# A change to a kernel

A Trainium2 kernel in raw Bass. Each change is traced through the code before it is run; then its result is given, and at the end why.

## The inputs

From the reference program:

~~~python
kernel_name = 'mk_gnn_preln_d4_gnn_r16_1abbb4'
~~~

The reference program's inputs, by name, type and shape:

~~~text
x: float32 [3125, 128]
src: int32 [100000]
dst: int32 [100000]
edge_attr_64: float32 [100000, 64]
edge_weight: float32 [100000]
L0_gnn_W: float32 [3, 128, 128]
L0_gnn_a_src: float32 [3, 128]
L0_gnn_a_dst: float32 [3, 128]
L0_gnn_b: float32 [3, 128]
L1_gnn_mW1: float32 [320, 128]
L1_gnn_mb1: float32 [128]
L1_gnn_mW2: float32 [128, 128]
L1_gnn_mb2: float32 [128]
L1_gnn_mW3: float32 [128, 128]
L1_gnn_mb3: float32 [128]
L1_gnn_uW1: float32 [256, 128]
L1_gnn_ub1: float32 [128]
L1_gnn_uW2: float32 [128, 128]
L1_gnn_ub2: float32 [128]
L1_gnn_gamma: float32 [128]
L1_gnn_beta: float32 [128]
L2_gnn_Wl0: float32 [128, 128]
L2_gnn_bl0: float32 [128]
L2_gnn_Wr0: float32 [128, 128]
L2_gnn_br0: float32 [128]
L2_gnn_att0: float32 [4, 32]
L2_gnn_bias0: float32 [128]
L2_gnn_g0: float32 [128]
L2_gnn_b0: float32 [128]
L2_gnn_Wl1: float32 [128, 128]
L2_gnn_bl1: float32 [128]
L2_gnn_Wr1: float32 [128, 128]
L2_gnn_br1: float32 [128]
L2_gnn_att1: float32 [4, 32]
L2_gnn_bias1: float32 [128]
L2_gnn_g1: float32 [128]
L2_gnn_b1: float32 [128]
L3_gnn_W1: float32 [128, 128]
L3_gnn_b1: float32 [128]
L3_gnn_g1: float32 [128]
L3_gnn_be1: float32 [128]
L3_gnn_W2: float32 [128, 128]
L3_gnn_b2: float32 [128]
L3_gnn_g2: float32 [128]
L3_gnn_be2: float32 [128]
~~~

## The kernel

This version passes the check below. Parts that the changes do not touch are left out, as marked.

~~~python
import concourse.bass as bass
from concourse import mybir
from contextlib import ExitStack, contextmanager
F32 = mybir.dt.float32
I32 = mybir.dt.int32
BF16 = mybir.dt.bfloat16
ALU = mybir.AluOpType
ACT = mybir.ActivationFunctionType
AX = mybir.AxisListType
N = 3125
E = 100000
D = 128
P = 128
BN = 128
NB = (N + BN - 1) // BN
NODES = NB * BN
REST = N - (NB - 1) * BN
CELLS = NB
TG = 4
GE = TG * P
NG = (E + NB * (GE - 1)) // GE
SLOTS = NG * GE
ET = 784
# ... lines 24 to 29 left out
SC_T = 8
RING = 8
HEADS = 4
HD = D // HEADS
EPS = 1e-5
PARTS = 3
BIG = float(2 ** 100)
OUTSIDE = -1048576.0
COLUMNS = NG * TG
COLUMN_PARTS = [min(P, COLUMNS - n) for n in range(0, COLUMNS, P)]
# ... lines 40 to 52 left out
    def sb(name, shape, dt=F32):
        return ctx.enter_context(nc.sbuf_tensor(f"{name}_{nc.next_id()}", shape, dt))
# ... lines 55 to 59 left out
    def step(ins):
        count[0] += 1
        ins.then_inc(sem, 1)
        eng.wait_ge(sem, count[0])
        return count[0]
    return step
def wait(eng, sem, value):
    if not isinstance(value, int) or value > 0:
        eng.wait_ge(sem, value)
def group_at(i, r):
    return i + r // RING, r % RING
def pipeline(nc, eng, c, depth, step):
    def blocks(g, n):
        if c is None:
            return [None] * n
        _, values = nc.values_load_multi_w_load_instructions(
            c.gblk[0:1, bass.ds(g, n)], engines=[eng.engine], min_val=0, max_val=NB - 1,
            skip_runtime_bounds_check_because="the sort counts the blocks that end before a group, NB - 1 at most")
        return values
    def plain(s, b, at):
        return [(*divmod(s + d, RING), b[s + d - at]) if 0 <= s + d < NG else None for d in range(depth)]
    b = blocks(0, depth)
    for s in range(1 - depth, 1):
        step(plain(s, b, 0))
    turns = (NG - depth) // RING
    with eng.Fori(0, turns) as i:
        b = blocks(RING * i + 1, RING + depth - 1)
        for j in range(1, RING + 1):
            step([(*group_at(i, j + d), b[j - 1 + d]) for d in range(depth)])
    last = RING * turns + 1
    b = blocks(last, NG - last)
    for s in range(last, NG):
        step(plain(s, b, last))
def sort_edges(nc, c, src, dst, w, ea, recs):
    with ExitStack() as ctx:
        sb, pb = buffers(nc, ctx)
# ... lines 96 to 98 left out
        before = sb("before", [CELLS, ET + 1, NB])
# ... lines 100 to 110 left out
        sb, pb = buffers(nc, ctx)
# ... lines 112 to 227 left out
def scatter_records(nc, c, ea, recs, vals, meta, iota32, before, base, gend):
    BATCHES = ET // SC_T
    with ExitStack() as ctx:
        sb, pb = buffers(nc, ctx)
        hot = [sb(f"hot{k}", [P, SC_T, 2, 32], BF16) for k in range(2)]
        hott = [sb(f"hott{k}", [64, SC_T * P], BF16) for k in range(2)]
# ... lines 234 to 243 left out
        prior = [sb(f"prior{k}", [P, SC_T]) for k in range(2)]
        recb = [sb(f"recb{k}", [P, SC_T, REC]) for k in range(2)]
        idxb = [sb(f"idxb{k}", [P, SC_T], I32) for k in range(2)]
# ... lines 247 to 253 left out
        with phase(nc, "consts", "hot_ready", "turned", "hott_out", "same_ready", "prior_ready", "ranked", "owned", "prior_out",
# ... lines 255 to 258 left out
            with nc.Block() as block:
                @block.sync
                def _(sp):
                    def load(i, k, last):
                        n = 2 * i + k
                        sp.wait_ge(scattered[k], i * (16 * SC_T))
                        at = bass.ds(n * SC_T, SC_T)
                        sp.dma_start(recb[k][0:112, :, 0:EF], head[0:112, at, :]).then_inc(ea_in[k], 16)
                        sp.dma_start(recb[k][112:P - 1, :, 0:EF], head[112:P - 1, at, :]).then_inc(ea_in[k], 16)
                        if last:
                            sp.dma_start(recb[k][P - 1:P, :, 0:EF], tail[:, at, :]).then_inc(ea_in[k], 16)
# ... lines 270 to 402 left out
def load_meta(nc, c, recs):
    parts = COLUMN_PARTS
    with ExitStack() as ctx:
        sb, pb = buffers(nc, ctx)
# ... lines 407 to 409 left out
        with phase(nc, "rows_in0", "rows_in1", "picked", "turned", "src_out", "dst_out", "consts") as \
                (in0, in1, picked, turned, src_out, dst_out, consts):
            rows_in = (in0, in1)
            with nc.Block() as block:
# ... lines 414 to 432 left out
                def _(act):
                    for n, rows in enumerate(parts):
# ... lines 435 to 438 left out
                        act.activation(wcols, ps[n % 2][:, 2, 0:rows], ACT.Copy).then_inc(src_out, 1)
# ... lines 440 to 464 left out
        sb, pb = buffers(nc, ctx)
# ... lines 466 to 469 left out
        at = sb("at", [P, PAIRS])
# ... lines 471 to 477 left out
        firsts = nc.dram_tensor(f"firsts_{nc.next_id()}", (NB * CELLS + 1, 1), I32, kind="Internal").ap()
# ... lines 479 to 546 left out
def spread_pairs(nc, c):
    with ExitStack() as ctx:
        sb, pb = buffers(nc, ctx)
        pick = [sb(f"pick{k}", [P, len(COLUMN_PARTS), 512]) for k in range(2)]
        mine = sb("mine", [P, len(COLUMN_PARTS)])
# ... lines 552 to 594 left out
def dense_tiles(nc, c, counts, weights):
    BATCHES = PAIRS // PB
    with ExitStack() as ctx:
        sb, pb = buffers(nc, ctx)
# ... lines 599 to 609 left out
        with phase(nc, "consts", "hots", "hot_ready", "opened", "paired", "cleared", "copied", "begun",
# ... lines 611 to 613 left out
            with nc.Block() as block:
                @block.gpsimd
                def _(g):
# ... lines 617 to 621 left out
                    g.memset(half[:, :], BIG / 2).then_inc(consts, 1)
# ... lines 623 to 625 left out
                    with g.Fori(0, NB) as b:
                        for r in range(CELLS // RUN):
                            g.wait_ge(logged[r], b + 1)
                            g.wait_ge(logs_out[r], b * 16)
                            g.sem_inc(begun, 1)
                            g.tensor_tensor(none[r][:, :, :], logs[r][:, :, :], far[r][:, :, :], ALU.subtract).then_inc(masked[r], 1)
                @block.vector
                def _(ve):
                    ve.wait_ge(consts, 6)
                    def heat(n, k):
                        ve.wait_ge(paired, (n - 1) * PB)
                        at = bass.ds(n * PB, PB)
                        for m in range(5):
                            value = c.pair[:, m, at].rearrange("p (a j) -> p a j", j=2).unsqueeze(2).to_broadcast([P, PB // 2, P, 2])
                            if m < 2:
                                ve.tensor_tensor(hot[k][:, m, :, :, :], iotan[:, :, :].unsqueeze(1).to_broadcast([P, PB // 2, P, 2]), value, ALU.is_equal).then_inc(hots, 1)
                            else:
                                if m == 2:
                                    ve.wait_ge(hots, 2 * n + 2)
                                ins = ve.tensor_tensor(hot[k][:, m, :, :, :], hot[k][:, 1, :, :, :], value, ALU.mult)
                        ins.then_inc(hot_ready, 1)
                    for n in range(2):
                        at = slice(n * PB, (n + 1) * PB)
                        for m in range(5):
                            value = c.pair[:, m, at].rearrange("p (a j) -> p a j", j=2).unsqueeze(2).to_broadcast([P, PB // 2, P, 2])
                            if m < 2:
                                ve.tensor_tensor(hot[n][:, m, :, :, :], iotan[:, :, :].unsqueeze(1).to_broadcast([P, PB // 2, P, 2]), value, ALU.is_equal).then_inc(hots, 1)
                            else:
                                if m == 2:
                                    ve.wait_ge(hots, 2 * n + 2)
# ... lines 656 to 661 left out
                def _(pe):
# ... lines 663 to 669 left out
                    with pe.Fori(0, BATCHES // 2) as i:
                        for k in range(2):
                            n = 2 * i + k
                            _, turn = nc.values_load_multi_w_load_instructions(
                                c.turn[0:1, bass.ds(n * PB, PB)], engines=[pe.engine], min_val=0, max_val=2 * SLOT - 2,
                                skip_runtime_bounds_check_because="the place of a cell among two runs")
# ... lines 676 to 679 left out
                            pe.sem_inc(begun, 1)
# ... lines 681 to 690 left out
                def _(act):
                    act.wait_ge(consts, 6)
                    act.wait_ge(opened, 1)
                    def clear(r, k, at):
                        act.activation(ps[:, k * SLOT:k * SLOT + RUN, :].rearrange("p q f -> p (q f)"),
                                       band[:, at, :, :].rearrange("p q a f -> p (q a f)"), ACT.Copy).then_inc(cleared, 1)
# ... lines 697 to 700 left out
                    def row(b, parity):
                        for r in range(CELLS // RUN):
# ... lines 703 to 708 left out
                            act.activation(both[r][:, :, :, :].rearrange("p q a f -> p (q a f)"),
                                           ps[:, k * SLOT:k * SLOT + RUN, :].rearrange("p q f -> p (q f)"), ACT.Copy).then_inc(copied, 1)
# ... lines 711 to 735 left out
def normalise(nc, c, x, out, relu=True, scale=None, shift=None, add_to=None, elu=False):
    with ExitStack() as ctx:
        sb, pb = buffers(nc, ctx)
# ... lines 739 to 745 left out
        rows = sb("ln_rows", [BN, 2, D])
        with phase(nc, "v", "rows_in", "var_ready", "std_ready", "coef_ready", "normed", "exped", "pre") as \
# ... lines 748 to 751 left out
            with nc.Block() as block:
                @block.sync
                def _(sp):
                    if not plain:
                        sp.dma_start(rows[:, 0, :], scale.partition_broadcast(BN)).then_inc(rows_in, 16)
                        sp.dma_start(rows[:, 1, :], shift.partition_broadcast(BN)).then_inc(rows_in, 16)
# ... lines 758 to 770 left out
                def _(ve):
# ... lines 772 to 784 left out
                    if not plain:
                        ve.wait_ge(rows_in, 32)
# ... lines 787 to 802 left out
def linear(nc, c, terms, width, out, addend=None, func=None, table=None, table_cols=None, row_scale=None):
    with ExitStack() as ctx:
        sb, pb = buffers(nc, ctx)
# ... lines 806 to 809 left out
        with phase(nc, "turned", "turned_out", "summed", "added", "applied", "stored") as \
                (turned, turned_out, summed, added, applied, stored):
            with nc.Block() as block:
# ... lines 813 to 842 left out
                def _(ve):
                    for b in range(NB):
# ... lines 845 to 847 left out
                        elif row_scale is not None:
                            ins = ve.tensor_scalar(out[:, b, 0:width], po[b % 2][:, 0:width], row_scale(b), None, ALU.mult)
# ... lines 850 to 852 left out
                @block.sync
                def _(sp):
                    if table is not None:
                        sp.wait_ge(added, NB)
# ... lines 857 to 867 stand in the diff
                                 in_offset=bass.IndirectOffsetOnAxis(ap=idxb[r][:, k:k + 1], axis=0)) \
                .then_inc(rows_in[r], 16)
    for r in range(RING):
        gather(0, r)
    with g.Fori(1, NG // RING) as i:
        for r in range(RING):
            gather(i, r)
    for r in range(NG % RING):
        gather(NG // RING, r)
def next_idx(act, c, idxb, idx_ready, rows_in, i, r):
    act.wait_ge(rows_in[r], (i + 1) * (16 * TG))
    act.activation(idxb[r][:, :], c.idx[:, bass.ds(RING * i + r + RING, 1), :], ACT.Copy).then_inc(idx_ready, 1)
def first_idx(act, c, idxb, idx_ready):
    for r in range(RING):
        act.activation(idxb[r][:, :], c.idx[:, r, :], ACT.Copy).then_inc(idx_ready, 1)
# ... lines 883 to 887 left out
def one_hot(ve, c, out, g, weight=None):
# ... lines 889 to 897 left out
def gat_pass(nc, c, counts):
# ... lines 899 to 904 left out
    with ExitStack() as ctx:
        sb, pb = buffers(nc, ctx)
# ... lines 907 to 914 left out
        ps_acc = [pb(f"ps_acc{k}", [P, 512]) for k in range(2)]
        width = lambda g: min(TURN, NB - g * TURN)
        with phase(nc, "logs_in0", "logs_in1", "told", "srow_a", "srow_v", "d8_ready", "bent_ready", "y_ready", "top_ready", "low_ready",
# ... lines 918 to 927 left out
            with nc.Block() as block:
                @block.sync
                def _(sp):
                    for b in range(NB):
                        wait(sp, top_ready, b - 1)
                        sp.dma_start(logs[b % 2][:, :], counts[b * P:(b + 1) * P, :]).then_inc(logs_in[b % 2], 16)
                @block.tensor
                def _(pe):
# ... lines 936 to 944 left out
                    def add_up(n):
                        b, g = divmod(n, GROUPS)
                        wait_out(pe, n)
                        if g == 0:
                            wait(pe, acc_done, b - 1)
# ... lines 950 to 973 left out
                def _(act):
                    for g in range(0, GROUPS, 2):
                        act.wait_ge(told, g + 1)
                        act.activation(srow[:, g * TURN * P:(g * TURN + width(g)) * P],
                                       ps_t[g % 4][:, 0:width(g), :].rearrange("p t f -> p (t f)"), ACT.Copy).then_inc(srow_a, 1)
# ... lines 979 to 985 left out
                    def weigh(b):
                        act.wait_ge(low_ready, b + 1)
                        act.activation(y[b % SPAN][:, :], y[b % SPAN][:, :], ACT.Exp, bias=low[b % 2][:, 0:1],
                                       accum_out=c.acc[:, b, D:D + 1]).then_inc(exped, 1)
# ... lines 990 to 992 left out
                    for b in range(NB):
                        for g in range(0, GROUPS, 2):
                            move(act, b * GROUPS + g, lambda to, of: act.activation(to, of, ACT.Copy)).then_inc(out_a, 1)
# ... lines 996 to 1000 left out
                def _(ve):
                    ve.tensor_scalar(d8[:, :], c.rows[:, :, D + 1], 1 - SLOPE, None, ALU.mult).then_inc(d8_ready, 1)
# ... lines 1003 to 1012 left out
                    def score(b):
# ... lines 1014 to 1020 left out
                        ve.tensor_scalar(low[b % 2][:, :], top[b % 2][:, :], -1.0, None, ALU.mult).then_inc(low_ready, 1)
                    def keep(b):
                        ve.wait_ge(summed, (b + 1) * GROUPS)
                        ve.tensor_copy(c.acc[:, b, 0:D], ps_acc[b % 2][:, 0:D]).then_inc(acc_done, 1)
# ... lines 1025 to 1040 left out
        sb, pb = buffers(nc, ctx)
# ... lines 1042 to 1070 left out
        sb, pb = buffers(nc, ctx)
# ... lines 1072 to 1118 left out
def load_rows(nc, pairs):
    with phase(nc, "loaded") as (loaded,):
        with nc.Block() as block:
            @block.sync
            def _(sp):
                for dst, src in pairs:
                    sp.dma_start(dst, src).then_inc(loaded, 16)
                sp.wait_ge(loaded, 16 * len(pairs))
MA = D + 2
def mlp_pass(nc, c, table, recs, w1, b1, w2, b2, hots, hotts):
    with ExitStack() as ctx:
        sb, pb = buffers(nc, ctx)
        rows = [sb(f"rows{r}", [P, TG, D]) for r in range(RING)]
        feat = [sb(f"feat{r}", [P, TG, EF]) for r in range(RING)]
        idxb = [sb(f"idxb{r}", [P, TG], I32) for r in range(RING)]
        hot = [sb(f"hot{r}", [P, TG, BN]) for r in range(RING)]
        dist = sb("dist", [BN, GE])
        hott = [sb(f"hott{k}", [BN, GE], BF16) for k in range(4)]
# ... lines 1137 to 1148 left out
        ps_acc = [pb(f"ps_acc{k}", [BN, 512]) for k in range(2)]
        rv = recs.rearrange("(g k p) f -> p g k f", p=P, k=TG)
        with phase(nc, "idx_ready", "in0", "in1", "in2", "in3", "in4", "in5", "in6", "in7", "feat0", "feat1", "feat2", "feat3", "feat4", "feat5", "feat6", "feat7", "w_in", "ones_set",
                   "hot_ready", "tgt_ready", "dist_ready", "hott_ready", "featt_ready", "featt_out",
                   "sum1", "gelu1", "sum2", "biased", "wcol", "gelu2", "agg_done", "acc_done", "begun",
                   "hst0", "hst1", "hst2", "hst3", "hst4", "hst5", "hst6", "hst7", "tst0", "tst1", "tst2", "tst3") as \
                (idx_ready, in0, in1, in2, in3, in4, in5, in6, in7, feat0, feat1, feat2, feat3, feat4, feat5, feat6, feat7, w_in, ones_set,
                 hot_ready, tgt_ready, dist_ready, hott_ready, featt_ready, featt_out,
                 sum1, gelu1, sum2, biased, wcol, gelu2, agg_done, acc_done, begun,
                 hst0, hst1, hst2, hst3, hst4, hst5, hst6, hst7, tst0, tst1, tst2, tst3):
            hot_stored, hott_stored = (hst0, hst1, hst2, hst3, hst4, hst5, hst6, hst7), (tst0, tst1, tst2, tst3)
            rows_in, feat_in = (in0, in1, in2, in3, in4, in5, in6, in7), (feat0, feat1, feat2, feat3, feat4, feat5, feat6, feat7)
# ... lines 1161 to 1167 stand in the diff
                    sp.dma_start(w2s[:, :], w2).then_inc(w_in, 16)
                    with nc.allow_non_contiguous_dma("one column"):
                        sp.dma_start(b1c[:, :], b1.rearrange("(f a) -> f a", a=1)).then_inc(w_in, 16)
                    sp.dma_start(b2r[:, 0, :], b2.partition_broadcast(P)).then_inc(w_in, 16)
                    def load(i, r):
                        wait(sp, featt_ready, RING * i + r - RING + 1)
                        sp.dma_start(feat[r][:, :, :], rv[:, bass.ds(RING * i + r, 1), :, 0:EF] if not isinstance(i, int)
                                     else rv[:, RING * i + r, :, 0:EF]).then_inc(feat_in[r], 16)
                    def store(i, r):
                        n = RING * i + r
                        at = bass.ds(n, 1)
                        sp.wait_ge(hot_ready, n + 1)
                        sp.sem_inc(begun, 1)
                        sp.dma_start(hots[:, at, :].rearrange("p o f -> p (o f)"), hot[r][:, :, :].rearrange("p q n -> p (q n)")) \
                            .then_inc(hot_stored[r], 16)
                        sp.wait_ge(hott_ready, n + 1)
                        sp.sem_inc(begun, 1)
                        sp.dma_start(hotts[:, at, :].rearrange("p o f -> p (o f)"), hott[r % 4][:, :]).then_inc(hott_stored[r % 4], 16)
# ... lines 1186 to 1202 left out
                def _(pe):
                    pe.wait_ge(w_in, 64)
                    pe.wait_ge(ones_set, 2)
                    def step(stages):
                        last, mid, first = stages
                        if last:
                            i, r, _ = last
                            g, k = RING * i + r, r % 2
                            pe.wait_ge(gelu1, g + 1)
                            wait(pe, biased, g - 1)
                            for q in range(TG):
                                ins = pe.matmul(ps_2[k][:, q, :], g1[k][:, q * P:(q + 1) * P], w2s[:, :],
                                                start=True, stop=True)
                            ins.then_inc(sum2, 1)
                        if mid:
                            i, r, b = mid
                            mg, mk = RING * i + r, r % 2
                            pe.wait_ge(hott_ready, mg + 1)
                            wait(pe, gelu1, mg - 1)
                            for m in range(PARTS):
                                pe.matmul(ps_1[mk][:, :], c.mine[:, bass.ds(b, 1), m, :].rearrange("p a f -> p (a f)"),
                                          hott[r % 4][:, :], start=m == 0, stop=False)
                            pe.wait_ge(featt_out, mg + 1)
                            pe.matmul(ps_1[mk][:, :], w1c[:, :], featt[mk][:, :], start=False, stop=False)
                            pe.wait_ge(rows_in[r], (i + 1) * (16 * TG))
                            for q in range(TG):
                                ins = pe.matmul(ps_1[mk][:, q * P:(q + 1) * P], rows[r][:, q, :], c.ident[:, :],
                                                is_transpose=True, start=False, stop=q == TG - 1)
                            ins.then_inc(sum1, 1)
                        if first:
                            i, r, _ = first
                            fg = RING * i + r
                            wait(pe, dist_ready, fg)
                            spread_targets(pe, c, ps_tgt, fg).then_inc(tgt_ready, 1)
                            pe.wait_ge(feat_in[r], (i + 1) * 16)
                            wait(pe, featt_out, fg)
                            pe.sem_inc(begun, 1)
                            for q in range(TG):
                                ins = pe.transpose(ps_featt[0:EF, q * P:(q + 1) * P], feat[r][:, q, :], c.ident[:, :])
                            ins.then_inc(featt_ready, 1)
                        if last:
                            i, r, _ = last
                            pe.wait_ge(gelu2, g + 1)
                            pe.wait_ge(wcol, g + 1)
                            wait(pe, acc_done, g - 1)
                            for q in range(TG):
                                ins = pe.matmul(ps_acc[k][:, 0:MA], hot[r][:, q, :], g2[k][:, q, :],
                                                start=q == 0, stop=q == TG - 1)
                            ins.then_inc(agg_done, 1)
                    pipeline(nc, pe, c, 3, step)
                @block.vector
                def _(ve):
# ... lines 1255 to 1257 left out
                    def step(stages):
                        last, _, first = stages
                        if last:
                            i, r, b = last
                            g, k = RING * i + r, r % 2
                            wait(ve, agg_done, g - 1)
                            ve.tensor_scalar(g2[k][:, :, D + 1], c.wgt[:, bass.ds(g, 1), :], 1.0, None, ALU.mult) \
                                .then_inc(wcol, 1)
                            ve.wait_ge(sum2, g + 1)
                            wait(ve, gelu2, g)
                            ve.tensor_tensor(u2[:, :, :], ps_2[k][:, :, :], b2r[:, :, :].to_broadcast([P, TG, D]), ALU.add) \
                                .then_inc(biased, 1)
                        if first:
                            i, r, _ = first
                            fg, fk = RING * i + r, r % 2
                            wait(ve, hot_stored[r], 16 * i)
                            one_hot(ve, c, hot[r], fg).then_inc(hot_ready, 1)
                            ve.wait_ge(featt_ready, fg + 1)
                            wait(ve, sum1, fg - 1)
                            ve.tensor_copy(featt[fk][:, :], ps_featt[0:EF, :]).then_inc(featt_out, 1)
                        if last:
                            ve.wait_ge(agg_done, g + 1)
                            wait(ve, acc_done, g)
                            ve.tensor_tensor(c.acc[:, bass.ds(b, 1), 0:MA], c.acc[:, bass.ds(b, 1), 0:MA],
                                             ps_acc[k][:, 0:MA].unsqueeze(1), ALU.add).then_inc(acc_done, 1)
                    pipeline(nc, ve, c, 3, step)
                @block.scalar
                def _(act):
                    act.wait_ge(w_in, 64)
                    first_idx(act, c, idxb, idx_ready)
                    def step(stages):
                        last, mid, first = stages
                        if last:
                            i, r, _ = last
                            g, k = RING * i + r, r % 2
# ... lines 1293 to 1305 stand in the diff
                            act.wait_ge(tgt_ready, g + 1)
                            wait(act, hott_ready, g)
                            act.activation(dist[:, :], ps_tgt[0:BN, :], ACT.Abs, bias=c.minus_p[0:BN, :]).then_inc(dist_ready, 1)
                            act.wait_ge(dist_ready, g + 1)
                            wait(act, sum1, g - 3)
                            wait(act, hott_stored[r % 4], 16 * (2 * i + r // 4))
                            act.activation(hott[r % 4][:, :], dist[:, :], ACT.Relu, bias=c.ones[0:BN, 0:1], scale=-1.0) \
                                .then_inc(hott_ready, 1)
                    pipeline(nc, act, None, 3, step)
HW = HD + 1
TW = HEADS * HW + HEADS
DIG = 16
DIGITS = ((0, 5, 3, 4), (4, 3, 3, 4), (8, 0, 7, 8))
def mask_tables(nc, c):
    SC = TG * HEADS
    CUT = SC + HEADS
    with ExitStack() as ctx:
        sb, pb = buffers(nc, ctx)
# ... lines 1324 to 1330 left out
        with phase(nc, "v", "consts", "sel_set", "blk_ready", "told", "even") as (v, consts, sel_set, blk_ready, told, even):
            with nc.Block() as block:
# ... lines 1333 to 1355 left out
                def _(ve):
                    step = chained(ve, v)
                    ve.tensor_copy(blk[:, :], c.gblk[:, :]).then_inc(blk_ready, 1)
                    step(ve.tensor_copy(low[:, :, :], c.dlo[:, :, :]))
                    ve.wait_ge(consts, 1)
                    for k, (at, shift, cap, values) in enumerate(DIGITS):
                        step(ve.tensor_scalar(digit_i[k][:, :, :], low[:, :, :], shift, cap, ALU.arith_shift_right, ALU.bitwise_and))
                        step(ve.tensor_copy(digit_f[k][:, :, :], digit_i[k][:, :, :]))
                        step(ve.tensor_tensor(c.digits[:, :, :, at:at + values].rearrange("p g q j -> p (g q) j"),
                                              iota8[:, 0:values].unsqueeze(1).to_broadcast([P, NG * TG, values]),
                                              digit_f[k][:, :, :].rearrange("p g q -> p (g q)").unsqueeze(2).to_broadcast([P, NG * TG, values]),
                                              ALU.is_equal))
                    ve.wait_ge(told, 1)
# ... lines 1369 to 1380 stand in the diff
        SC = TG * HEADS
        CUT = SC + HEADS
        rows = [sb(f"rows{r}", [P, TG, TW]) for r in range(RING)]
        idxb = [sb(f"idxb{r}", [P, TG], I32) for r in range(RING)]
        hot = [sb(f"hot{r}", [P, TG, BN]) for r in range(RING)]
        hott = [sb(f"hott{r}", [BN, GE], BF16) for r in range(RING)]
        sc = [sb(f"sc{r}", [P, CUT]) for r in range(RING)]
        bent = [sb(f"bent{k}", [D, GE]) for k in range(2)]
        parts = [sb(f"parts{k}", [P, P], BF16) for k in range(2)]
        res = sb("res", [P, CUT])
        srow = sb("srow", [P, P], BF16)
        gtop = sb("gtop", [BN, HEADS])
        there = sb("there", [P, SC])
        t = [sb(f"t{k}", [P, CUT]) for k in range(4)]
# ... lines 1395 to 1400 stand in the diff
        ps_e = pb("ps_e", [D, 512])
        ps_sc = pb("ps_sc", [P, 512])
        ps_srow = pb("ps_srow", [P, 1024], BF16)
        ps_top = [pb(f"ps_top{k}", [BN, 512]) for k in range(TOPS)]
        ps_node = pb("ps_node", [P, 512])
        ps_acc = pb("ps_acc", [BN, 512])
        with phase(nc, "idx_ready", "in0", "in1", "in2", "in3", "in4", "in5", "in6", "in7",
# ... lines 1408 to 1442 stand in the diff
                    ve.wait_ge(att_set, 1)
# ... lines 1444 to 1457 stand in the diff
                            wait(ve, agg_done, g - 1)
                            ve.tensor_tensor(val[k][:, :, :, :],
                                             rows[r][:, :, 0:HEADS * HW].rearrange("p q (f h) -> p q f h", h=HEADS),
# ... lines 1461 to 1468 stand in the diff
                            wi, wr, _ = weights
                            wg = RING * wi + wr
                            ve.wait_ge(at_edges, wg + 1)
                            ve.tensor_reduce(there[:, :].rearrange("p (q h) -> p q h", q=TG),
                                             ps_node[:, 0:PARTS * SC].rearrange("p (q m h) -> p q h m", q=TG, m=PARTS),
                                             AX.X, ALU.add).then_inc(summed, 1)
                            ve.wait_ge(summed, wg + 1)
                            ve.tensor_tensor(t[wr % 4][:, 0:SC], sc[wr][:, 0:SC], there[:, :], ALU.subtract).then_inc(t_ready, 1)
                        if score:
# ... lines 1478 to 1480 left out
                            ve.tensor_tensor(sc[sr][:, 0:SC].rearrange("p (q h) -> p q h", q=TG),
                                             ps_sc[:, 0:SC].rearrange("p (q h) -> p q h", q=TG),
                                             rows[sr][:, :, HEADS * HW:TW], ALU.add).then_inc(sc_out, 1)
                        if maxima:
# ... lines 1485 to 1487 left out
                            reset = c.reset[:, bass.ds(mg, 1)]
# ... lines 1489 to 1495 left out
                        if score or merge:
# ... lines 1497 to 1499 left out
                            hi, mid, lo = (parts[ck][:, m * CUT:(m + 1) * CUT] for m in range(PARTS))
                            ve.wait_ge(hi_out, n + 1)
                            wait(ve, lo_out, n)
                            ve.tensor_tensor(res[:, :], sc[cr][:, :], hi, ALU.subtract).then_inc(res_ready, 1)
                        if maxima:
                            top(1)
                        if score or merge:
                            ve.wait_ge(mid_out, n + 1)
                            ve.tensor_tensor(lo, res[:, :], mid, ALU.subtract).then_inc(lo_out, 1)
                        if maxima:
                            top(2)
# ... lines 1511 to 1519 stand in the diff
                            ve.scalar_tensor_tensor(new, last, reset, gtop[:, :], ALU.add, ALU.max).then_inc(newtop, 1)
# ... lines 1521 to 1527 stand in the diff
                    first_idx(act, c, idxb, idx_ready)
                    def step(stages):
                        sums, weights, merge, maxima, score, edges = stages
                        if maxima:
                            mg = RING * maxima[0] + maxima[1]
                            act.wait_ge(srow_ready, mg + 1)
                            wait(act, tops, HEADS * mg)
                            act.activation(srow[:, :], ps_srow[:, 0:P], ACT.Copy).then_inc(srow_out, 1)
                        if score or merge:
                            cr = score[1] if score else (merge[1] + 2) % RING
                            n = RING * score[0] + score[1] if score else RING * merge[0] + merge[1] + 2
                            ck = cr % 2
                            wait(act, srow_ready, n - 1)
                            wait(act, at_edges, n - 3)
                            hi, mid = (parts[ck][:, m * CUT:(m + 1) * CUT] for m in range(2))
                            if score:
                                act.activation(parts[ck][:, 64:P], c.digits[:, bass.ds(n, 1), :, :].rearrange("p a q j -> p (a q j)"),
                                               ACT.Copy).then_inc(dig_out, 1)
                                act.wait_ge(sc_out, n + 1)
                            if merge:
                                act.wait_ge(newtop, RING * merge[0] + merge[1] + 1)
                            act.activation(hi, sc[cr][:, :], ACT.Copy).then_inc(hi_out, 1)
                        if weights:
                            i, r, _ = weights
                            g, k = RING * i + r, r % 2
                            act.wait_ge(t_ready, g + 1)
                            act.wait_ge(drop_ready, g + 1)
                            wait(act, val_ready, g - 1)
                            wait(act, faded_ok, g - 1)
                            act.activation(p[k][:, :], t[r % 4][:, :], ACT.Exp).then_inc(p_ready, 1)
                        if score or merge:
                            act.wait_ge(res_ready, n + 1)
                            act.activation(mid, res[:, :], ACT.Copy).then_inc(mid_out, 1)
                        if edges:
                            ei, er, _ = edges
                            eg = RING * ei + er
# ... lines 1564 to 1572 stand in the diff
                    def step(stages):
                        sums, weights, _, maxima, score, edges = stages
                        if maxima:
                            mi, mr, _ = maxima
# ... lines 1577 to 1580 left out
                            pe.transpose(ps_srow[:, 0:P], parts[mr % 2][:, :], c.identb[:, :]).then_inc(srow_ready, 1)
                        if weights:
# ... lines 1583 to 1586 left out
                            maxima_parts = parts[r % 2][0:BN, 0:PARTS * CUT].rearrange("p (m j) -> p m j", m=PARTS)[:, :, SC:CUT]
# ... lines 1588 to 1611 left out
                        if sums:
                            i, r, _ = sums
                            g, k = RING * i + r, r % 2
                            pe.wait_ge(val_ready, g + 1)
                            wait(pe, acc_done, g)
                            for q in range(TG):
                                ins = pe.matmul(ps_acc[:, 0:HEADS * HW], hot[r][:, q, :],
                                                val[k][:, q, :, :].rearrange("p f h -> p (f h)"),
                                                start=q == 0, stop=q == TG - 1)
                            ins.then_inc(agg_done, 1)
# ... lines 1622 to 1641 stand in the diff
        sb, pb = buffers(nc, ctx)
        wt = [sb(f"wt{k}", [P, NB, P]) for k in range(RINGS)]
        ps_acc = [pb(f"ps_acc{k}", [P, 512]) for k in range(2)]
        with phase(nc, "w_in0", "w_in1", "w_in2", "agg_done", "acc_done") as (w_in0, w_in1, w_in2, agg_done, acc_done):
            w_in = (w_in0, w_in1, w_in2)
            with nc.Block() as block:
                @block.sync
                def _(sp):
                    for b in range(NB):
                        wait(sp, agg_done, b - RINGS + 1)
# ... lines 1652 to 1654 left out
                def _(pe):
                    for b in range(NB):
                        pe.wait_ge(w_in[b % RINGS], (b // RINGS + 1) * 16)
                        wait(pe, acc_done, b - 1)
# ... lines 1659 to 1661 left out
                        ins.then_inc(agg_done, 1)
                @block.vector
                def _(ve):
                    for b in range(NB):
                        ve.wait_ge(agg_done, b + 1)
                        ve.tensor_copy(c.acc[:, b, 0:D], ps_acc[b % 2][:, 0:D]).then_inc(acc_done, 1)
def cut_rows(ve, step, c, rows):
    hi, mid, lo = (c.mine[:, :, m, :] for m in range(PARTS))
    step(ve.tensor_copy(hi, rows))
    step(ve.tensor_tensor(c.other[:, :, :], rows, hi, ALU.subtract))
    step(ve.tensor_copy(mid, c.other[:, :, :]))
    step(ve.tensor_tensor(lo, c.other[:, :, :], mid, ALU.subtract))
# ... lines 1674 to 1679 left out
def gnn_kernel(nc, a, out):
    c = Chip()
    dram = lambda name, rows, cols: nc.dram_tensor(name, (rows, cols), F32, kind="Internal").ap()
    recs = dram("records", SLOTS + ET, REC)
    counts = dram("log_counts", NODES, NODES)
# ... lines 1685 to 1690 stand in the diff
    rest = lambda ap: ap[N - REST:N, :]
    full = [BN, NB, D]
    with ExitStack() as ctx:
        sb, pb = buffers(nc, ctx)
# ... lines 1695 to 1698 left out
        c.gblk = sb("gblk", [1, NG], I32)
# ... lines 1700 to 1723 left out
        c.acc = sb("acc", [BN, NB, GW])
# ... lines 1725 to 1736 left out
        with ExitStack() as layer:
# ... lines 1738 to 1740 left out
            rows2 = lb("rows2", [BN, NB, 2 * D])
# ... lines 1742 to 1752 left out
            def before(ve, step):
# ... lines 1754 to 1775 left out
        with ExitStack() as layer:
# ... lines 1777 to 1779 left out
            attr = lb("attr", [BN, 1, D])
# ... lines 1781 to 1788 left out
            for l in ("0", "1"):
                with ExitStack() as prep:
                    rows2 = buffers(nc, prep)[0]("rows2", [BN, NB, D + TW])
# ... lines 1792 to 1796 left out
                    def turn(ve, step):
                        for to, of in ((w[:, 0:D], 0), (w[:, D:2 * D], 1), (brow[:, 0, :], 2), (brow[:, 1, :], 3), (attr[:, 0, :], 4)):
                            ve.tensor_copy(to.rearrange("p (f h) -> p h f", h=HEADS), raw[:, of, :].rearrange("p (h f) -> p h f", h=HEADS))
                        step(ve.memset(rows2[:, :, 2 * D:2 * D + HEADS], 1.0))
                    vector_steps(nc, turn)
                    linear(nc, c, [(c.h, w[:, :])], 2 * D, rows2, addend=lambda b: brow[:, :, :].rearrange("p a f -> p (a f)"))
                    def before(ve, step):
                        linear_part = rows2[:, :, 2 * D + HEADS:D + TW]
                        step(ve.tensor_tensor(c.other[:, :, :], rows2[:, :, D:2 * D], attr[:, :, :].to_broadcast(full), ALU.mult))
                        step(ve.tensor_reduce(den[:, :, :], c.other[:, :, :].rearrange("p b (f h) -> p b h f", h=HEADS), AX.X, ALU.add))
                        step(ve.tensor_scalar(linear_part, den[:, :, :], 0.2, None, ALU.mult))
                        step(ve.memset(linear_part[64:P, NB - 1, :], -BIG))
# ... lines 1809 to 1816 stand in the diff
                    for h in range(HEADS):
                        step(ve.tensor_tensor(c.other[:, :, h * HD:(h + 1) * HD],
                                              c.acc[:, :, 0:D].rearrange("p b (f h) -> p b h f", h=HEADS)[:, :, h, :],
                                              den[:, :, h:h + 1].to_broadcast([BN, NB, HD]), ALU.mult))
# ... lines 1821 to 1880 left out
~~~

## The check

Each version is built for the chip and then run in the instruction-level simulator with its race detector on. The run must end, and the outputs must be finite and agree with the reference within bounds. A version can fail by a data race, a semaphore race, a deadlock, NaN or inf, wrong values, a read of memory that it has not written, or a refusal by the build. The simulator fills memory that was never written with NaN and refuses most reads of bytes that still belong to an earlier tile.

## Change 1, to the kernel above

~~~diff
--- before.py
+++ after.py
@@ -857,11 +857,11 @@
                         sp.dma_start(table.rearrange("(b p) f -> p b f", p=BN), out[:, :, 0:table_cols]) \
                             .then_inc(stored, 16)
                         sp.wait_ge(stored, 16)
-def gather_rows(g, table, rows, idxb, idx_ready, rows_in, agg_done, begun):
+def gather_rows(g, table, rows, idxb, idx_ready, rows_in, rows_used, begun):
     def gather(i, r):
         n = RING * i + r
         g.wait_ge(idx_ready, n + 1)
-        wait(g, agg_done, n - RING + 1)
+        wait(g, rows_used, n - RING + 1)
         g.sem_inc(begun, 1)
         for k in range(TG):
             g.indirect_dma_start(out=rows[r][:, k, :], out_offset=None, in_=table,
@@ -1161,7 +1161,7 @@
             with nc.Block() as block:
                 @block.gpsimd
                 def _(g):
-                    gather_rows(g, table, rows, idxb, idx_ready, rows_in, agg_done, begun)
+                    gather_rows(g, table, rows, idxb, idx_ready, rows_in, sum1, begun)
                 @block.sync
                 def _(sp):
                     sp.dma_start(w1c[:, :], w1[2 * D:2 * D + EF, :]).then_inc(w_in, 16)
@@ -1293,13 +1293,13 @@
                             act.wait_ge(biased, g + 1)
                             wait(act, agg_done, g - 1)
                             act.activation(g2[k][:, :, 0:D], u2[:, :, :], ACT.Gelu_apprx_tanh).then_inc(gelu2, 1)
-                            next_idx(act, c, idxb, idx_ready, rows_in, i, r)
                         if mid:
                             g, k = RING * mid[0] + mid[1], mid[1] % 2
                             act.wait_ge(sum1, g + 1)
                             wait(act, sum2, g - 1)
                             act.activation(g1[k][:, :], ps_1[k][:, :], ACT.Gelu_apprx_tanh, bias=b1c[:, 0:1]) \
                                 .then_inc(gelu1, 1)
+                            next_idx(act, c, idxb, idx_ready, rows_in, mid[0], mid[1])
                         if first:
                             i, r, _ = first
                             g = RING * i + r
@@ -1369,12 +1369,12 @@
                     step(ve.tensor_copy(apart[:, :], ps[:, 0:NG]))
                     step(ve.tensor_tensor(c.reset[:, 1:NG], apart[:, 1:NG], apart[:, 0:NG - 1], ALU.not_equal))
                     step(ve.memset(c.reset[:, 0:1], 1.0))
-                    step(ve.tensor_scalar(c.reset[:, :], c.reset[:, :], -BIG, None, ALU.mult))
+                    step(ve.tensor_scalar(c.reset[:, :], c.reset[:, :], -16 * BIG, None, ALU.mult))
                 @block.tensor
                 def _(pe):
                     pe.wait_ge(blk_ready, 1)
                     pe.matmul(ps[:, 0:NG], c.ones[0:1, :], blk[:, :], start=True, stop=True).then_inc(told, 1)
-def gatv2_pass(nc, c, table, att, hots, hotts):
+def gatv2_pass(nc, c, table, att, hots, hotts, targets):
     TOPS = 3
     with ExitStack() as ctx:
         sb, pb = buffers(nc, ctx)
@@ -1395,6 +1395,8 @@
         p = [sb(f"p{k}", [P, CUT]) for k in range(2)]
         val = [sb(f"val{k}", [P, TG, HW, HEADS]) for k in range(2)]
         faded = sb("faded", [BN, HW, HEADS])
+        acc = [sb(f"acc{k}", [BN, HEADS * HW]) for k in range(2)]
+        mine = [sb(f"mine{r}", [BN, PARTS, D], BF16) for r in range(RING)]
         picked = sb("picked", [D, D])
         att1 = sb("att1", [D, HEADS])
         att4 = sb("att4", [D, HEADS])
@@ -1408,35 +1410,45 @@
                    "hin0", "hin1", "hin2", "hin3", "hin4", "hin5", "hin6", "hin7", "att_set", "att_cols", "cut_set",
                    "sum_e", "bent_ready", "sc_ready", "sc_out", "dig_out", "hi_out", "res_ready", "mid_out", "lo_out", "srow_ready", "srow_out",
                    "tops", "topped", "newtop", "drop_ready", "at_edges", "summed", "t_ready", "p_ready", "val_ready", "agg_done",
-                   "faded_ok", "acc_done", "begun") as \
+                   "faded_ok", "acc_done", "kept", "begun") as \
                 (idx_ready, in0, in1, in2, in3, in4, in5, in6, in7,
                  hin0, hin1, hin2, hin3, hin4, hin5, hin6, hin7, att_set, att_cols, cut_set,
                  sum_e, bent_ready, sc_ready, sc_out, dig_out, hi_out, res_ready, mid_out, lo_out, srow_ready, srow_out,
                  tops, topped, newtop, drop_ready, at_edges, summed, t_ready, p_ready, val_ready, agg_done,
-                 faded_ok, acc_done, begun):
+                 faded_ok, acc_done, kept, begun):
             rows_in = (in0, in1, in2, in3, in4, in5, in6, in7)
             hots_in = (hin0, hin1, hin2, hin3, hin4, hin5, hin6, hin7)
             with nc.Block() as block:
                 @block.gpsimd
                 def _(g):
-                    gather_rows(g, table, rows, idxb, idx_ready, rows_in, agg_done, begun)
+                    gather_rows(g, table, rows, idxb, idx_ready, rows_in, val_ready, begun)
                 @block.sync
                 def _(sp):
-                    def load(i, r):
+                    def blocks(g, n):
+                        _, values = nc.values_load_multi_w_load_instructions(
+                            c.gblk[0:1, bass.ds(g, n)], engines=[sp.engine], min_val=0, max_val=NB - 1,
+                            skip_runtime_bounds_check_because="the sort counts the blocks that end before a group, NB - 1 at most")
+                        return values
+                    def load(i, r, b):
                         n = RING * i + r
                         at = bass.ds(n, 1)
                         wait(sp, agg_done, n - RING + 1)
                         sp.sem_inc(begun, 1)
                         sp.dma_start(hott[r][:, :], hotts[:, at, :].rearrange("p o f -> p (o f)")).then_inc(hots_in[r], 16)
+                        sp.dma_start(mine[r][:, :, :].rearrange("p m f -> p (m f)"),
+                                     targets[:, bass.ds(b, 1), :].rearrange("p o f -> p (o f)")).then_inc(hots_in[r], 16)
                         sp.dma_start(hot[r][:, :, :].rearrange("p q n -> p (q n)"), hots[:, at, :].rearrange("p o f -> p (o f)")) \
                             .then_inc(hots_in[r], 16)
+                    b = blocks(0, RING)
                     for r in range(RING):
-                        load(0, r)
+                        load(0, r, b[r])
                     with sp.Fori(1, NG // RING) as i:
+                        b = blocks(RING * i, RING)
                         for r in range(RING):
-                            load(i, r)
+                            load(i, r, b[r])
+                    b = blocks(NG - NG % RING, NG % RING)
                     for r in range(NG % RING):
-                        load(NG // RING, r)
+                        load(NG // RING, r, b[r])
                 @block.vector
                 def _(ve):
                     ve.tensor_tensor(picked[:, :], c.ident[:, :], att, ALU.mult).then_inc(att_set, 1)
@@ -1444,14 +1456,14 @@
                     ve.tensor_reduce(att1[:, :], picked[:, :].rearrange("p (f h) -> p h f", h=HEADS), AX.X, ALU.add).then_inc(att_set, 1)
                     ve.wait_ge(att_set, 2)
                     ve.tensor_scalar(att4[:, :], att1[:, :], 0.8, None, ALU.mult).then_inc(att_cols, 1)
-                    for buf in (*sc, *parts):
+                    for buf in (*sc, *parts, *acc):
                         ins = ve.memset(buf[:, :], 0.0)
                     ins.then_inc(cut_set, 1)
                     ve.wait_ge(cut_set, 1)
                     def step(stages):
                         sums, weights, merge, maxima, score, _ = stages
                         if sums:
-                            i, r, b = sums
+                            i, r, _ = sums
                             g, k = RING * i + r, r % 2
                             ve.wait_ge(rows_in[r], (i + 1) * (16 * TG))
                             ve.wait_ge(p_ready, g + 1)
@@ -1461,8 +1473,7 @@
                                              p[k][:, 0:SC].rearrange("p (q h) -> p q h", q=TG).unsqueeze(2)
                                              .to_broadcast([P, TG, HW, HEADS]), ALU.mult).then_inc(val_ready, 1)
                             wait(ve, acc_done, g)
-                            ve.tensor_tensor(faded[:, :, :], c.acc[:, bass.ds(b, 1), 0:HEADS * HW]
-                                             .rearrange("p a (f h) -> p (a f) h", h=HEADS),
+                            ve.tensor_tensor(faded[:, :, :], acc[(r - 1) % 2][:, :].rearrange("p (f h) -> p f h", h=HEADS),
                                              p[k][:, SC:CUT].unsqueeze(1).to_broadcast([BN, HW, HEADS]), ALU.mult) \
                                 .then_inc(faded_ok, 1)
                         if weights:
@@ -1511,9 +1522,9 @@
                         if sums:
                             ve.wait_ge(agg_done, g + 1)
                             ve.wait_ge(faded_ok, g + 1)
-                            ve.tensor_tensor(c.acc[:, bass.ds(b, 1), 0:HEADS * HW],
-                                             faded[:, :, :].rearrange("p f h -> p (f h)").unsqueeze(1),
-                                             ps_acc[:, 0:HEADS * HW].unsqueeze(1), ALU.add).then_inc(acc_done, 1)
+                            wait(ve, kept, g - 1)
+                            ve.tensor_tensor(acc[r % 2][:, :], faded[:, :, :].rearrange("p f h -> p (f h)"),
+                                             ps_acc[:, 0:HEADS * HW], ALU.add).then_inc(acc_done, 1)
                         if maxima:
                             top(3)
                             ve.wait_ge(topped, HEADS * mg + HEADS)
@@ -1521,7 +1532,7 @@
                             ve.wait_ge(newtop, mg + 1)
                             wait(ve, p_ready, mg - 3)
                             ve.scalar_tensor_tensor(t[mr % 4][:, SC:CUT], last, reset, new, ALU.add, ALU.subtract).then_inc(drop_ready, 1)
-                    pipeline(nc, ve, c, 6, step)
+                    pipeline(nc, ve, None, 6, step)
                 @block.scalar
                 def _(act):
                     act.wait_ge(cut_set, 1)
@@ -1564,9 +1575,13 @@
                             act.wait_ge(sum_e, eg + 1)
                             wait(act, sc_ready, eg - 1)
                             act.activation(bent[er % 2][:, :], ps_e[:, :], ACT.Relu).then_inc(bent_ready, 1)
+                            next_idx(act, c, idxb, idx_ready, rows_in, ei, er)
                         if sums:
-                            next_idx(act, c, idxb, idx_ready, rows_in, sums[0], sums[1])
-                    pipeline(nc, act, None, 6, step)
+                            i, r, b = sums
+                            act.wait_ge(acc_done, RING * i + r + 1)
+                            wait(act, kept, RING * i + r)
+                            act.activation(c.acc[:, bass.ds(b, 1), 0:HEADS * HW], acc[r % 2][:, :].unsqueeze(1), ACT.Copy).then_inc(kept, 1)
+                    pipeline(nc, act, c, 6, step)
                 @block.tensor
                 def _(pe):
                     pe.wait_ge(att_cols, 1)
@@ -1622,20 +1637,19 @@
                         if maxima:
                             spread_scores((3,))
                         if edges:
-                            i, r, b = edges
+                            i, r, _ = edges
                             eg = RING * i + r
-                            pe.wait_ge(hots_in[r], (i + 1) * 32)
+                            pe.wait_ge(hots_in[r], (i + 1) * 48)
                             wait(pe, bent_ready, eg)
                             for m in range(PARTS):
-                                pe.matmul(ps_e[:, :], c.mine[:, bass.ds(b, 1), m, :].rearrange("p a f -> p (a f)"),
-                                          hott[r][:, :], start=m == 0, stop=False)
+                                pe.matmul(ps_e[:, :], mine[r][:, m, :], hott[r][:, :], start=m == 0, stop=False)
                             pe.wait_ge(rows_in[r], (i + 1) * (16 * TG))
                             for q in range(TG):
                                 ins = pe.matmul(ps_e[:, q * P:(q + 1) * P],
                                                 rows[r][:, q, 0:D],
                                                 c.ident[:, :], is_transpose=True, start=False, stop=q == TG - 1)
                             ins.then_inc(sum_e, 1)
-                    pipeline(nc, pe, c, 6, step)
+                    pipeline(nc, pe, None, 6, step)
 def gcn_pass(nc, c, weights):
     RINGS = 3
     with ExitStack() as ctx:
@@ -1685,6 +1699,7 @@
     weights = dram("edge_weights", NODES, NODES)
     src_tab = dram("source_table", NODES, D)
     head_tab = dram("head_table", NODES, TW)
+    targets = nc.dram_tensor("targets", (BN, NB, PARTS * D), BF16, kind="Internal").ap()
     hots = nc.dram_tensor("one_hots", (P, NG, GE), F32, kind="Internal").ap()
     hotts = nc.dram_tensor("one_hots_t", (BN, NG, GE), BF16, kind="Internal").ap()
     whole = lambda ap: ap[0:N - REST, :].rearrange("(b p) f -> p b f", p=BN)
@@ -1809,8 +1824,9 @@
                         cut_rows(ve, step, c, rows2[:, :, 0:D])
                         step(ve.memset(c.acc[:, :, :], 0.0))
                     vector_steps(nc, before)
-                    load_rows(nc, [(head_tab.rearrange("(b p) f -> p b f", p=BN), rows2[:, :, D:D + TW])])
-                gatv2_pass(nc, c, head_tab, attr[:, 0, :], hots, hotts)
+                    load_rows(nc, [(head_tab.rearrange("(b p) f -> p b f", p=BN), rows2[:, :, D:D + TW]),
+                                   (targets, c.mine[:, :, :, :].rearrange("p b m f -> p b (m f)"))])
+                gatv2_pass(nc, c, head_tab, attr[:, 0, :], hots, hotts, targets)
                 def divide(ve, step):
                     step(ve.tensor_scalar(den[:, :, :], c.acc[:, :, D:HEADS * HW], 1e-16, None, ALU.add))
                     step(ve.reciprocal(den[:, :, :], den[:, :, :]))
~~~

### Trace

1. Hunks in order.
- `gather_rows`: the slot-release semaphore is renamed `rows_used`.
- `mlp_pass`: gathers release on `sum1`; `next_idx` moves from `last` to `mid` (`idxb`, `idx_ready`, `c.idx`).
- `mask_tables`: `c.reset` is scaled by `-16 * BIG`.
- `gatv2_pass`: new SBUF `acc[2]` of [128, 132] fp32, `mine[8]` of [128, 3, 128] bf16, semaphore `kept`, argument `targets`.
- Gathers release on `val_ready`; SP loads block numbers and adds a third DMA on `hots_in[r]`.
- Vector: memsets `acc`, `faded` reads `acc[(r - 1) % 2]`, the sum goes to `acc[r % 2]`, pipeline without `c`.
- Scalar: `next_idx` moves to `edges`; new copy into `c.acc[:, ds(b, 1)]`; pipeline with `c`.
- Tensor: waits `(i + 1) * 48`, reads `mine[r]`, pipeline without `c`.
- New DRAM `targets`, stored from `c.mine`.

2. Constants. NB = 25, GE = 512, NG = (100000 + 25·511) // 512 = 112775 // 512 = 220. NG // RING = 27, NG % RING = 4. In `pipeline`, stage d of step s is group s + d. Depth 3: turns = 217 // 8 = 27, the loop covers s = 1..216, static steps 217..219. Depth 6: turns = 214 // 8 = 26, the loop covers s = 1..208, static steps 209..219.

3. `mlp_pass` gathers on `sum1`. Gather n waits `sum1 >= n - 7`, so group n − 8 has finished its `mid` matmuls. The only printed reader of `rows[r]` is the transposing matmul that carries `sum1`, and the Trainium skill (PSUM — Partial Sum Buffer) states that matmuls complete in program order. The slot is free at that count. Can `rows_in[r]` reach (i+1)·64 through a later group's increments? Gather n + 8 needs `idx_ready >= n + 9`, issued by `next_idx` for group n after `rows_in[r] >= (i + 1) * 64`. The threshold is passed before new increments start.

4. The index of the moved `next_idx` in `mlp_pass`. The read is `c.idx[:, bass.ds(RING * i + r + RING, 1), :]`, group + 8. Before the change the argument was the `last` group: the loop reached s = 216, index 224, and the static steps reached 219, index 227. After it, `mid` is s + 1: the loop reaches group 217, index 225, and static steps 217 and 218 give groups 218 and 219, index at most 227. The overall maximum stays 227, so any allocation that served the old code has at least 228 columns. The allocation of `c.idx` is left out. The builder's range for the dynamic index is 8·26 + 9 + 8 = 225, inside 228. `mid` is present once for each of groups 0..219 (s = −1..218), so `idx_ready` counts 8 + 220 in group order.

5. The same read in `gatv2_pass`. `edges` is s + 5: prologue groups 0..5, loop groups 6..213 (index up to 221), static 214..219 (index up to 227). In range by step 4. The write to `idxb[r]` follows `rows_in[r] >= (i + 1) * 64`, so the gather that read the old indices has completed. The gather for group eg + 8 reads the new ones after `idx_ready >= eg + 9`.

6. `gatv2_pass` gathers on `val_ready`. Gather n waits `val_ready >= n - 7`, the `val` multiply of group n − 8 = g. Are the other readers of `rows[r]` ordered before it? The PE transposes carry `sum_e`, which feeds `bent_ready`, then the score matmul behind `sc_ready`. The vector score add reads `rows[sr][:, :, HEADS * HW:TW]` and increments `sc_out`; scalar waits `sc_out >= n + 1` at its score stage, three steps before it issues the `Exp` that increments `p_ready` for the same group, and `val` waits `p_ready >= g + 1`. So `sc_out(g)` precedes `val(g)`. The vector wait on `sc_ready` sits in lines 1478 to 1480, left out. Vector's own wait on `rows_in[r]` for group g comes before `val(g)`, hence before gather g + 8 adds increments.

7. `hots_in`. Three DMAs of 16 give 48 per use; PE waits 48, 96, ..., up to 28·48 = 1344 for slots 0..3. The next load of slot r waits `agg_done >= n - 7`, after the `sums` matmuls of group n − 8, which come after that group's `edges` matmuls that read `mine[r]` and `hott[r]`. No other printed line waits on `hots_in`. SP reads `c.gblk` at 0..7, 8i..8i+7 for i = 1..26, and 216..219, all below 220. `targets` is bf16 on both sides, no cast, and `load_rows` waits `16 * 2` before its block ends.

8. The `acc` ring. Sum(g) writes `acc[g % 2]`. Readers of the old content: `faded(g − 1)`, covered by `faded_ok >= g + 1` counted on the same engine, and the scalar copy of g − 2, covered by `wait(ve, kept, g - 1)`. `faded(g)` reads `acc[(g − 1) % 2]` after `acc_done >= g`. For g = 0 it reads `acc[1]`; `acc[1]` is the last memset, carrying `cut_set`, and vector waits on it. The copy of g waits `acc_done >= g + 1`, and `kept >= g` orders two copies into the same block of `c.acc`. The last group of a block writes last.

9. Deadlock over the new waits? At step s scalar waits `acc_done >= s + 1`. Vector's sum(s) needs `agg_done(s)`, `kept >= s − 1` (copy at step s − 2) and the earlier part of its step, which needs `hi_out`, `mid_out`, `srow_out` and `p_ready(s)`; scalar issues all of those before the copy. `next_idx` for s + 5 needs gather s + 5, which needs `val_ready >= s − 2` and the index written at step s − 8. PE's `edges` waits `bent_ready >= s + 5`, done at scalar's step s − 1. No cycle among printed lines.

10. Values at a block boundary. Old code faded `c.acc[b]`, zero at a fresh block; new code fades the previous block's sum, so the factor must be exactly 0. The exponent is `(last + reset) - new` with reset = −16·2^100 = −2^104, finite in fp32. Padding scores are near −BIG (`memset(linear_part[64:P, NB - 1, :], -BIG)`), so `new = max(last + reset, gtop)` is `gtop` when `gtop` is above about −16·BIG. For a node with no edges and `gtop` of a few −BIG, the exponent is about −2^104 + a few 2^100, still hugely negative, and `Exp` gives 0. With the old −BIG it could have been 0, factor 1; the scaling removes that. `last` is reset at every boundary, so it does not drift towards overflow. How `gtop` is masked is left out. Finite `acc` times 0 is 0. A block without groups keeps the zero from `memset(c.acc, 0.0)`.

11. Operands and space. The new sum has one PSUM input with static addresses; the scalar copy is fp32 SBUF to SBUF at a register offset, all starting at partition 0. Growth per partition: 8·768 + 2·528 = 7200 bytes. Printed buffers of the pass total about 52 KiB before this growth (`rows` 17408, `hot` 16384, `hott` 8192, `val` 4224, `bent` 4096, plus small ones), and `mlp_pass` prints `rows` 16384, `hot` 16384, `dist` and `hott` under different layer buffers. The full total cannot be formed. Scalar now holds 13 loaded values, the number PE and vector held before.

12. Weighing. No printed line gives a certain fault. The riskiest new access is the gather overwriting `rows[r]` at `val_ready >= n - 7`, closed by `ve.wait_ge(p_ready, g + 1)` ahead of the `val` multiply; next comes the fade at block boundaries, closed by `-16 * BIG`. Residual risks are SBUF space and register use on scalar and SP. The version is expected to pass.

Verdict before the run: it passes the check (chance of passing: 77 in 100).

### Result

The version passed the check. It also gave the right result on a Trainium2 chip.

## Why change 1 passed

A near version failed with a data race:

~~~text
RaceCondition: Single-core race (core 0)
WRITE(acc_4448) without proper synchronization with prior op WRITE(acc_4448) which is Activation instruction #4440, but this WRITE is only synchronized with Activation instructions through #4439.
Prior Instruction I-21368 : ACT Activation out=[dt.float32@acc_4448_set:R[Activation_tmp_21366][[3400, 128], [1, 132]]] in=[dt.float32@acc1_18981_set:[[132, 128], [1, 132]], 0, 1, 0] func=ActivationFunctionType.Copy  update:S[kept_19044]++1
[cut]
~~~

From that version to this one:

~~~diff
--- before.py
+++ after.py
@@ -1580,4 +1580,5 @@
                             i, r, b = sums
                             act.wait_ge(acc_done, RING * i + r + 1)
+                            wait(act, kept, RING * i + r)
                             act.activation(c.acc[:, bass.ds(b, 1), 0:HEADS * HW], acc[r % 2][:, :].unsqueeze(1), ACT.Copy).then_inc(kept, 1)
                     pipeline(nc, act, c, 6, step)
~~~

The most fragile new line is the scalar copy that publishes each group's running sum: `act.activation(c.acc[:, bass.ds(b, 1), 0:HEADS * HW], acc[r % 2][:, :].unsqueeze(1), ACT.Copy)`. Consecutive groups of one block load the same `b` from `c.gblk`, so copy g − 1 and copy g write the same 132 columns of `c.acc`, and the later one must land last.

`acc_done >= g + 1` does not order them in every step: on `kept`, vector's sum for group g waits only `wait(ve, kept, g - 1)`, which covers copies up to g − 2. While a step has a `score` or `merge` stage, vector also waits on `hi_out` and `mid_out` before its sum, and scalar issues those after copy g − 1; steps 218 and 219 have neither stage. The line `wait(act, kept, RING * i + r)` asks for `kept >= g`, the completion of copy g − 1.

The near version lacks that line. Its message shows a write to `acc_4448` synchronized with Activation instructions only through #4439, while the prior write #4440 (I-21368) is a Copy from `acc1_18981` at a register offset that increments `kept`. The second write is cut from the message; the one added line stands directly before the next group's copy and removes the race, so it is that copy, out of `acc0`. The groups are likely 217 and 218: in step 217 the scalar instruction before the copy is the `mid` copy, which vector does wait for, and this fits #4439.

The rule comes from the message: two overlapping writes on ScalarE need a wait or an explicit drain between them even though they are on one engine. The Trainium skill (PSUM — Partial Sum Buffer) calls the ScalarE queue strict FIFO; no chip run of the near version is shown. Before the change, vector's `wait(ve, acc_done, g)` ordered its updates of `c.acc`.

The trace in hindsight. Step 8 decided it: "`kept >= g` orders two copies into the same block of `c.acc`" names the line the near version lacks. Step 12 ranked the gather and the fade above this copy, though the near run broke here. Steps 4 and 5 rested on the left-out allocation of `c.idx`, step 6 on the left-out wait on `sc_ready`, step 10 on the left-out masking of `gtop`. The pass settles the doubts of steps 11 and 12 on SBUF space and on registers for scalar and SP; the correct result on the chip settles the fade at block boundaries for these inputs.

To carry over. When a change adds a per-iteration write at a register-held offset that can repeat between iterations, check for a wait or an explicit drain that covers the previous write, also on the same engine, as on ScalarE here. A wait that arrives through another engine may cover only the write two iterations back.
